# A change to a kernel

A Trainium2 kernel in raw Bass. Each change is traced through the code before it is run; then its result is given, and at the end why.

## The inputs

The reference program's inputs, by name, type and shape:

~~~text
L0_attn_x: float32 [2, 2048, 512]
L0_attn_norm_scale: float32 [512]
L0_attn_in_proj_w: float32 [512, 2312]
L0_attn_conv_weight: float32 [4, 1024]
L0_attn_conv_bias: float32 [1024]
L0_attn_A_log: float32 [8]
L0_attn_dt_bias: float32 [8]
L0_attn_D: float32 [1024]
L0_attn_out_proj_w: float32 [1024, 512]
L0_ffn_router_w: float32 [64, 512]
L0_ffn_router_bias: float32 [64]
L0_ffn_gate_w: float32 [64, 128, 512]
L0_ffn_up_w: float32 [64, 128, 512]
L0_ffn_down_w: float32 [64, 512, 128]
L0_ffn_sh_gate_w: float32 [2, 512, 512]
L0_ffn_sh_up_w: float32 [2, 512, 512]
L0_ffn_sh_down_w: float32 [2, 512, 512]
~~~

## The kernel

This version passes the check below. Parts that the changes do not touch are left out, as marked.

~~~python
from contextlib import ExitStack
import concourse.bass as bass
from concourse import mybir
ALU = mybir.AluOpType
ACT = mybir.ActivationFunctionType
F32 = mybir.dt.float32
F32R = mybir.dt.float32r
BF16 = mybir.dt.bfloat16
U32 = mybir.dt.uint32
AX_X = mybir.AxisListType.X
P = 128
BATCH, SEQ, D = 2, 2048, 512
T = BATCH * SEQ
KD = D // P
E, K, F, CAP = 64, 4, 128, 64
SLOTS = E * CAP
ROW = D + 2 * K + 1
# ... lines 18 to 22 left out
BR = 512
NR = T // BR
TR = BR // P
BS = 256
NS = T // BS
TS = BS // P
# ... lines 29 to 35 left out
EU = 3
EY = 5
EW = KD * 2 * F + D
PAIR_UNIT = (NR + 1) * UN + 3
LATE = NR + 1 + XB
# ... lines 41 to 44 left out
OWN = ["late_loaded", "x_stored", "added", "merged", "merged_near", "slots_cleared", "acc_cleared", "last_read"] + [
    f"rows_sent{u}" for u in range(HR)]
DI, NH, DS, CONV = 1024, 8, 128, 4
HP = DI // NH
CI = DI // P
BM = 256
NM = T // BM
TM = BM // P
XM = 3
LO_AT = 32
CR = LO_AT + NH
PROJ = 2 * DI + NH + 2 * DS
SPLIT_COL = NH + 6 * P
# ... lines 58 to 74 left out
class Region:
    def __init__(self, nc, tag, first):
        self.nc, self.tag, self.next = nc, tag, first
    def __call__(self, name, shape, dt=F32, like=None, past=0):
# ... lines 79 to 83 left out
        at = self.next
        self.next += (size + 31) // 32 * 32
        return self.nc.alloc_sbuf_tensor_at(f"{self.tag}_{name}", shape, dt, offset=at)
# ... lines 87 to 98 left out
def make_constants(nc, c, pool):
    built = c.built
    g = nc.gpsimd
    g.memset(c.ones[:], 1.0).then_inc(built, 1)
# ... lines 103 to 107 left out
    g.memset(c.picks[:], 0.0).then_inc(built, 1)
# ... lines 109 to 113 left out
    g.affine_select(out=c.upto[:], in_=c.ones[:], compare_op=ALU.is_ge, fill=0.0, base=0,
                    pattern=[[1, P]], channel_multiplier=-1).then_inc(built, 1)
    g.affine_select(out=c.before[:], in_=c.ones[:], compare_op=ALU.is_ge, fill=0.0, base=-1,
# ... lines 117 to 119 left out
    g.affine_select(out=c.picks[:], in_=c.picks[:], compare_op=ALU.not_equal, fill=1.0, base=0,
# ... lines 121 to 124 left out
    g.affine_select(out=c.picks[:], in_=c.picks[:], compare_op=ALU.not_equal, fill=1.0, base=-LO_AT,
# ... lines 126 to 132 left out
    g.tensor_copy(c.ones_bf[:], c.ones[:]).then_inc(built, 1)
# ... lines 134 to 136 left out
def ffn(nc, tag, c, sems, src, acc, xg, turned, shw, routw, routb, ew, first_token, clear_slots, merge_all, prior=None):
# ... lines 138 to 146 left out
    with ExitStack() as ctx:
# ... lines 148 to 150 left out
        f.follow, f.sems = None, {}
# ... lines 152 to 154 left out
        sb = Region(nc, tag, c.first_byte)
        w_hi, w_lo = sb("w_hi", [P, SHW], F32R), sb("w_lo", [P, SHW], F32R)
        w_at, gap = c.first_byte, LINE - 64
        sb = Region(nc, tag, c.first_byte + SHARED_AT)
        hts_hi, hts_lo = [None, None], [None, None]
        hts_hi[0], hts_lo[0] = sb("hts_hi0", [P, KD, BS], F32R, w_at, gap), sb("hts_lo0", [P, KD, BS], F32R, w_at, gap)
        sb = Region(nc, tag, c.first_byte + HS_AT)
# ... lines 162 to 174 left out
        htr_hi, htr_lo = rt("htr_hi", [P, 2, BR], F32R, w_at), rt("htr_lo", [P, 2, BR], F32R, w_at)
        logit_t = rt("logit_t", [P, BR])
# ... lines 177 to 188 left out
        rows = [ex(f"rows{u}", [P, ROW]) for u in range(EU)]
# ... lines 190 to 226 left out
        added, merged, merged_near, last_read = sem("added"), sem("merged"), sem("merged_near"), sem("last_read")
        LAST_READ = 32 if merge_all else 16
# ... lines 229 to 237 left out
        norms = lambda at: at // TS + 1 if at < TR else at // TR + 2
# ... lines 239 to 256 left out
        def sends_block(g):
            b, p = divmod(g, POS)
            return b - 1 if p == 2 and NR < b - 1 < NS - 3 else None
        pair_added, block_added, n = {}, {}, 0
        for g in range(NS * POS):
            b, q = sends_block(g), begins(g)
            if b is not None:
                n += 1
                block_added[b] = 16 * n
# ... lines 266 to 269 left out
        block_added[NS - 3] = ALL_ADDED + 16
        block_added[NS - 2] = ALL_ADDED + 32
        def sync(sp):
# ... lines 273 to 277 left out
            def load_pair(q):
                u = q % EU
                if q < EU:
                    for v in range(HR):
                        sp.wait_ge(rows_sent[v], 16 * TR * K * len(range(v, NR, HR)))
# ... lines 283 to 287 left out
                sp.dma_start(rows[u][:], xg_q[q]).then_inc(rows_loaded[u], 16)
# ... lines 289 to 313 left out
            def load_router():
                sp.dma_start(r_raw, routw.rearrange("p (k e) -> p k e", k=KD)).then_inc(small_loaded, 16)
                sp.dma_start(rbias[:], routb.to_broadcast([P, E])).then_inc(small_loaded, 16)
# ... lines 317 to 331 left out
            def program():
# ... lines 333 to 344 left out
                    load_xs(1)
                for b in range(NS):
                    if b + 1 < NR:
                        sp.wait_ge(hr_ready, (b + 1) * TR)
                        if b == 0 and not prior:
                            sp.wait_ge(hs_mid, TS)
                        sp.dma_start(xr[:], src_r[b + 1]).then_inc(xr_loaded, 16)
                    if b < NR:
                        store_turned(b, 0)
                    if 1 <= b <= NR + 1:
                        sp.wait_ge(acc_ready, b * TS)
                        sp.dma_start(acc_s[b - 1], xs[:, (b - 1) % XB, :, :]).then_inc(x_stored, 16)
                    if b < NR:
                        for k in range(1, KD):
                            store_turned(b, k)
                    if b + 1 in FROM_MEMORY:
                        load_turned(b + 1)
                    for g in range(b * POS, (b + 1) * POS):
                        q = begins(g)
                        if q and q - 1 + EU < PAIRS:
                            load_pair(q - 1 + EU)
                        if g == b * POS + 6 and b + 2 < LATE:
                            load_xs(b + 2)
                        if g == b * POS + 6 and b == NR + 1:
                            for q in range(EU):
                                load_pair(q)
                if f.follow:
                    f.follow.sp.early()
                for j in range(TS):
                    sp.wait_ge(acc_ready, (NS - 1) * TS + j + 1)
                    sp.dma_start(acc_s[NS - 1][:, j, :], xs[:, (NS - 1) % XB, j, :]).then_inc(x_stored, 16)
                sp.wait_ge(x_stored, 16 * (NR + 1 + TS))
            part = Names()
            part.early, part.program = early, program
            return part
        def gpsimd(pool):
            g_ = nc.gpsimd
            def inv_std(r):
                for at, n in [(0, TS), (TS, TS)] if r == 0 else [(r * TR, TR)]:
                    pool.wait_ge(var_ready, norms(at))
                    g_.tensor_tensor(rstd[:, at:at + n], var_eps[:, at:at + n], c.neg_half[:, 0:n],
                                     ALU.pow).then_inc(rstd_ready, 1)
            def send_rows(r, first, count):
                if first == 0:
                    wait_apart(c, g_, (slots_cleared, 16 if clear_slots else 0), (slot_ready, r + 1))
                for at in range(first, first + count):
                    j = at // K
                    g_.indirect_dma_start(
                        out=xg, out_offset=bass.IndirectOffsetOnAxis(ap=slot_now[r % HR][:, at:at + 1], axis=0),
                        in_=hr[r % HR][:, j, :], in_offset=None, bounds_check=SLOTS - 1,
                        oob_is_err=False).then_inc(rows_sent[r % HR], 16)
            def clear_acc(i):
                first = (NR + 1) * BS
                n = (2 * HALF - first) // (CLEARS * P)
                at = first + i * n * P
                pool.dma_start(acc[at:at + n * P, :].rearrange("(p a) d -> p a d", p=P),
                               zeros[:, 0:D].unsqueeze(1).to_broadcast([P, n, D])).then_inc(acc_cleared, 16)
            def add_block(b, before):
                pool.wait_ge(acc_ready, (b + 1) * TS)
                if before:
                    pool.wait_ge(added, before)
                pool.dma_start(acc_s[b], xs[:, b % XB, :, :], accum_op=ALU.add).then_inc(added, 16)
            def add_pair(q, before):
                wait_apart(c, g_, (y_ready, q + 1), (row_no_ready, q + 1), (added, before))
                g_.indirect_dma_start(
                    out=acc, out_offset=bass.IndirectOffsetOnAxis(ap=row_no[:, q:q + 1], axis=0),
                    in_=y[q % EY][:], in_offset=None, bounds_check=2 * HALF - 1, oob_is_err=True,
                    compute_op=ALU.add).then_inc(added, 16)
            def merge(first, rows, done):
                pool.dma_start(acc[first:first + rows, :], acc[HALF + first:HALF + first + rows, :], accum_op=ALU.add,
                               max_dma_last_dim=8192).then_inc(done, 16)
            def early():
                inv_std(0)
            def program():
# ... lines 419 to 422 left out
                if clear_slots:
                    n = SLOTS // P
                    pool.wait_ge(w_lo_done, PIECES)
                    pool.dma_start(xg.rearrange("(p a) d -> p (a d)", p=P).rearrange("p (n m) -> p n m", n=n),
                                   zeros[:, :].unsqueeze(1).to_broadcast([P, n, ROW])).then_inc(slots_cleared, 16)
                inv_std(1)
                for b in range(1, NR + 2):
                    for u in range(UN):
                        for half, full in enumerate((gate_full, up_full)):
# ... lines 432 to 435 left out
                            if u >= UN // 2 and b <= NR:
                                pool.wait_ge(full, b * UN + u + 1)
                                send_rows(b - 1, 2 * (n - UN), 2)
                        if u == UN // 2 - 1 and b + 1 < NR:
                            inv_std(b + 1)
                    if b <= CLEARS:
                        clear_acc(b - 1)
                pool.wait_ge(acc_cleared, 16 * CLEARS)
                pool.wait_ge(x_stored, 16 * (NR + 1))
                before, freed = 0, None
                for g in range(NS * POS):
                    b, q = sends_block(g), begins(g)
                    if b is not None:
                        add_block(b, before)
                        before, freed = block_added[b], b + XB
                    if q:
                        add_pair(q - 1, before)
                        before = pair_added[q - 1]
                        if freed:
                            wait(pool, late_loaded, 16 * (freed - LATE))
                            pool.dma_start(xs[:, freed % XB, :, :], src_s[freed]).then_inc(late_loaded, 16)
                            freed = None
                pool.wait_ge(added, ALL_ADDED)
                if f.follow:
                    f.follow.pool.first()
                add_block(NS - 3, ALL_ADDED)
                pool.wait_ge(hs_mid, own(NS - 1) * TS)
                last = xs[:, (NS - 1) % XB, :, :]
                pool.dma_start(last, acc_s[NS - 1], accum_op=ALU.add).then_inc(last_read, 16)
                if merge_all:
                    merge((NS - 2) * BS, BS, merged_near)
                    pool.wait_ge(last_read, 16)
                    pool.dma_start(last, odd_s[NS - 1], accum_op=ALU.add).then_inc(last_read, 16)
                    for i in range(NR - 2):
                        merge(i * BR, BR, merged)
                    pool.wait_ge(added, block_added[NS - 3])
                    merge((NR - 2) * BR, BR, merged)
                    pool.wait_ge(merged_near, 16)
                add_block(NS - 2, ALL_ADDED)
                if f.follow:
                    f.follow.pool.early()
                pool.wait_ge(added, block_added[NS - 2])
                if merge_all:
                    pool.wait_ge(merged, 16 * (NR - 1))
            part = Names()
            part.early, part.program = early, program
            return part
        def scalar(act):
            a = nc.scalar
            def split(o):
                i = order[o]
                act.wait_ge(piece_loaded[slot_of[o]], 16 * uses(o))
                if prior and o == 3:
                    act.wait_ge(prior.out_full, NM * TM)
                a.activation(w_hi[:, i * PIECE:(i + 1) * PIECE], stage[slot_of[o]], ACT.Copy).then_inc(w_hi_done, 1)
            def normed(b):
                rows_of = xs[:, b % XB, :, :]
                if b == 0 and not prior:
                    rows_of = xr
                else:
                    act.wait_ge(*loaded(b))
                act.wait_ge(mean_ready, norms(b * TS))
                act.wait_ge(rstd_ready, norms(b * TS))
                wait(act, ts_full, 2 * own(b) - 2)
                for j in range(TS):
                    at = b * TS + j
                    a.activation(hs[:, j, :], rows_of[:, j, :], ACT.Identity,
                                 bias=neg_mean[:, at:at + 1]).then_inc(hs_mid, 1)
                for j in range(TS):
                    at = b * TS + j
                    act.wait_ge(hs_mid, own(b) * TS - TS + j + 1)
                    a.activation(hs[:, j, :], hs[:, j, :], ACT.Identity,
                                 scale=rstd[:, at:at + 1]).then_inc(hs_ready, 1)
            def turned_s(b, half):
                act.wait_ge(ts_full, 2 * own(b) - 1 + half)
                a.activation(hts_hi[b % 2][:, 2 * half:2 * half + 2, :], turned_in(b, half)[:, :, :], ACT.Copy).then_inc(hts_hi_ready, 1)
# ... lines 512 to 516 left out
            def product_hi(i):
# ... lines 518 to 520 left out
                a.activation(act_hi[:, i % 2, :, :], prod[:, i % 2, :, :], ACT.Copy).then_inc(act_hi_ready, 1)
            def turned_r(r, k):
# ... lines 523 to 528 left out
                a.activation(htr_hi[:, k % 2, :], p_x0[:], ACT.Copy).then_inc(htr_hi_ready, 1)
            def turn_logits(r):
# ... lines 531 to 534 left out
                a.activation(logit_t[:], p_x1[:], ACT.Copy).then_inc(logit_t_ready, 1)
# ... lines 536 to 538 left out
            def rows_out(q):
                act.wait_ge(xt_full, q + 1)
                a.activation(xt[:, q % 2, :, :], p_x0[:, :].rearrange("p (k t) -> p k t", k=KD), ACT.Copy).then_inc(xt_ready, 1)
# ... lines 542 to 546 left out
            def expert_out(q):
                act.wait_ge(y_full, q + 1)
                if q >= EY:
                    act.wait_ge(added, pair_added[q - EY])
                a.activation(y[q % EY][:], p_x2[:], ACT.Copy).then_inc(y_ready, 1)
# ... lines 552 to 571 left out
            def program():
# ... lines 573 to 581 left out
                a.activation(r_both[:, :, 0, :], r_view, ACT.Copy).then_inc(r_split, 1)
                for b in range(NS):
                    for u in range(UN):
                        i, g = b * UN + u, b * POS + 3 * u
                        routes, turns = b < NR, b + 1 < NS and b + 1 not in FROM_MEMORY
# ... lines 587 to 614 left out
                        if f.follow and b == NS - 1:
                            f.follow.act.early(u)
# ... lines 617 to 619 left out
        def tensor(pe):
# ... lines 621 to 703 left out
            def turn_rows(q):
                pe.wait_ge(rows_loaded[q % EU], 16 * (q // EU + 1))
                wait(pe, xt_ready, q)
                for k in range(KD):
                    mm = t.matmul(p_x0[:, k * P:(k + 1) * P], rows[q % EU][:, k * P:(k + 1) * P], c.ident[:],
# ... lines 709 to 752 left out
            def program():
# ... lines 754 to 757 left out
                for b in range(NS):
                    for u in range(UN):
                        i, g = b * UN + u, b * POS + 3 * u
                        routes, turns = b < NR, b + 1 < NS and b + 1 not in FROM_MEMORY
# ... lines 762 to 791 left out
                        if f.follow and b == NS - 1:
                            f.follow.pe.early(u)
                down(NS * UN - 1)
# ... lines 795 to 797 left out
        def vector(dve):
# ... lines 799 to 828 left out
            def norm_apply(r):
# ... lines 830 to 832 left out
                for j in range(TR):
                    at = r * TR + j
                    v.tensor_scalar(hr[u][:, j, 0:D], xr[:, j, :], mv[:, at, 0:1], rstd[:, at:at + 1],
# ... lines 836 to 841 left out
            def choose_best(r):
# ... lines 843 to 847 left out
                v.tensor_tensor(biased[:], p_logit, rbias[:].unsqueeze(1).to_broadcast([P, TR, E]), ALU.add)
                link(v.tensor_reduce(top_logit[:], p_logit, AX_X, ALU.max))
                v.tensor_tensor(expo[:], p_logit, top_logit[:].unsqueeze(2).to_broadcast([P, TR, E]),
# ... lines 851 to 858 left out
            def mark_chosen(r):
                link(v.tensor_tensor(
                    onehot[:].rearrange("p j k e -> p (j k) e"),
                    c.expert_no[:].unsqueeze(1).to_broadcast([P, TR * K, E]),
                    choice[:].rearrange("p j k -> p (j k)").unsqueeze(2).to_broadcast([P, TR * K, E]),
                    ALU.is_equal))
                with nc.allow_low_precision(reason="a sum of zeros and at most one 1"):
                    v.tensor_reduce(chosen[:], onehot[:].rearrange("p j k e -> p j e k"), AX_X,
                                    ALU.add).then_inc(chosen_ready, 1)
            def assign_slots(r):
# ... lines 869 to 873 left out
                link(v.tensor_tensor(picked[:], onehot[:], place[:].unsqueeze(2).to_broadcast([P, TR, K, E]), ALU.mult))
# ... lines 875 to 879 left out
            def assign_weights(r):
                u = r % HR
                dve.wait_ge(expo_ready, r + 1)
                link(v.tensor_tensor(picked[:], onehot[:], expo[:].unsqueeze(2).to_broadcast([P, TR, K, E]), ALU.mult))
# ... lines 884 to 886 left out
                v.tensor_tensor(hr[u][:, :, R_WEIGHT:R_WEIGHT + K], weight[:],
                                wsum[:].unsqueeze(2).to_broadcast([P, TR, K]), ALU.mult).then_inc(slot_ready, 1)
# ... lines 889 to 903 left out
            def finish(b):
                dve.wait_ge(down_done, (b + 1) * UN)
                dve.wait_ge(*loaded(b))
                if b == NS - 1:
# ... lines 908 to 911 left out
            def know(q):
                u = q % EU
                token = rows[u][:, R_TOKEN:R_TOKEN + 1]
# ... lines 915 to 917 left out
                link(v.scalar_tensor_tensor(hit[:], rows[u][:, R_SLOT:R_SLOT + K], c.slot_no[:, q:q + 1],
                                            rows[u][:, R_WEIGHT:R_WEIGHT + K], ALU.is_equal, ALU.mult))
# ... lines 920 to 955 left out
            def program():
# ... lines 957 to 969 left out
                for b in range(NS):
                    for u in range(UN):
                        i, g = b * UN + u, b * POS + 3 * u
                        routes, turns = b < NR, b + 1 < NS and b + 1 not in FROM_MEMORY
                        if routes and u == 0 and b > 0:
                            norm_apply(b)
                        if u == 0 and 1 <= b <= NR:
                            assign_slots(b - 1)
                        if u == 1 and 1 <= b <= NR:
                            assign_weights(b - 1)
                            if b == NR:
# ... lines 981 to 1001 left out
                        if b + 1 < NR and u == 1:
# ... lines 1003 to 1010 left out
                        if f.follow and b == NS - 1:
                            f.follow.dve.early(u)
                finish(NS - 1)
# ... lines 1014 to 1016 left out
        f.sp, f.pool, f.act, f.pe, f.dve = (
            sync(nc.sync), gpsimd(nc.gpsimd), scalar(nc.scalar), tensor(nc.tensor), vector(nc.vector))
        f.up_full, f.down_done, f.acc_ready, f.added, f.ts_full, f.act_hi_ready, f.y_full = (
            up_full, down_done, acc_ready, added, ts_full, act_hi_ready, y_full)
        f.TURNED = 2 * own(NS - 1)
        f.BEFORE_LAST_ADDED, f.ALL_ADDED = block_added[NS - 2], ALL_ADDED
        return f
def mamba(nc, c, s, src, dst, ins, prior):
# ... lines 1025 to 1032 left out
    STAGES = 4
    SLOT_OF = [0, 1, 2, 3, 0, 1, 2, 3, 2, 0, 1, 0, 1, 0]
    UPFRONT = IN_PIECES - 1
    SSM_PIECE, GATE_PIECE = 2, 2 + CI // 2
    HALO = CONV - 1
    CLEARED = len([name for name in prior.sems if name not in OWN])
    JOBS = 5 + 2 * CI
    J_DT, J_C, J_B, J_TOK, J_CUM = 0, 1, 2, 3, 6
    J_SSM = [4, 5, 7, 8, 9, 10, 11, 12]
    J_GATE = list(range(13, 21))
    IN_X, IN_Y = [J_GATE[2], J_GATE[3]], [None, J_GATE[4]]
    RING = [job for job in range(JOBS) if job not in IN_X + IN_Y]
    with ExitStack() as ctx:
        def ps(name, shape, dt=F32):
            return ctx.enter_context(nc.psum_tensor(f"m_{name}", shape, dt))
        def sem(name):
            return s(f"m_{name}")
        sb = Region(nc, "m", c.first_byte + ROUTED_AT)
        w_at, gap = c.first_byte, LINE - 64
        wi_a = (sb("wi_a_hi", [P, KD, SPLIT_COL - NH], F32R, w_at), sb("wi_a_lo", [P, KD, SPLIT_COL - NH], F32R, w_at))
        w_dt = sb("w_dt", [P, KD, CR], F32R)
        h, bt = sb("h", [P, TM, D]), sb("bt", [P, BM])
        ht_hi, ht_lo = sb("ht_hi", [P, KD, BM], F32R, w_at, gap), sb("ht_lo", [P, KD, BM], F32R, w_at, gap)
        sb.next += (w_at - sb.next) % LINE
        both, x = Region(nc, "m", sb.next), [None] * XM
        stage = [sb("stage0", [P, KD * 2 * P]), sb("stage1", [P, KD * 2 * P])]
        y_hi, y_lo = [both("y_hi0", [P, CI, P], F32R)], [both("y_lo0", [P, CI, P], F32R)]
        nscale, convw, convb, dskip = sb("nscale", [P, KD]), sb("convw", [P, CI, CONV]), sb("convb", [P, CI]), sb("dskip", [P, CI])
        dtb, a_neg = sb("dtb", [P, NH]), sb("a_neg", [P, NH])
        assert sb.next <= prior.pairs_end
        x[0], ct = sb("x0", [P, TM, D]), sb("ct", [P, BM])
        early = sb.next
        dtt = sb("dtt", [CR, BM])
        cum_t = Region(nc, "m", early)("cum_t", [NH, BM])
        tok = sb("tok", [P, TM * P + TM * NH])
        btok = tok[:, 0:TM * P].rearrange("p (j n) -> p j n", j=TM)
        dtraw = tok[:, TM * P:]
        dtv, nabs, dt, la = sb("dtv", [P, TM, NH]), sb("nabs", [P, TM, NH]), sb("dt", [P, TM, NH]), sb("la", [P, TM, NH])
        stats, mv = sb("stats", [P, TM, 6]), sb("mv", [P, TM, 2])
        var2, inv2 = sb("var2", [P, 2, TM]), sb("inv2", [P, 2, TM])
        one_inv, mean_inv = sb("one_inv", [P, TM]), sb("mean_inv", [P, TM])
        cum_rows = sb("cum_rows", [CR, BM], F32R)
        cb = sb("cb", [P, TM, P])
        cum = sb("cum", [P, 2, TM, NH])
        pick = sb("pick", [CR, NH], F32R)
        to_end, etot = sb("to_end", [P, TM, NH]), sb("etot", [P, TM, NH])
        state_dec = sb("state_dec", [P, NH, HP])
        sb = Region(nc, "m", c.first_byte)
        wi_b_hi = sb("wi_b_hi", [P, B_PIECES, KD, 2 * P], F32R)
        wo_hi = sb("wo_hi", [P, CI, D], F32R)
        both = Region(nc, "m", sb.next)
        gate = sb("gate", [P, CI, BM])
        y_hi.append(both("y_hi1", [P, CI, P], F32R))
        y_lo.append(both("y_lo1", [P, CI, P], F32R))
        wi_b = wi_b_hi, sb("wi_b_lo", [P, B_PIECES, KD, 2 * P], F32R)
        wo_lo = sb("wo_lo", [P, CI, D], F32R)
        xt = sb("xt", [P, CI, BM])
        sb = Region(nc, "m", c.first_byte + SHARED_AT)
        both = Region(nc, "m", sb.next)
        ssm = sb("ssm", [P, CI, HALO + BM])
        stage += [both("stage2", [P, KD * 2 * P]), both("stage3", [P, KD * 2 * P])]
        sb = Region(nc, "m", c.first_byte + HS_AT)
        x[2], x[1] = sb("x2", [P, TM, D]), sb("x1", [P, TM, D])
        cdec_both = sb("cdec", [P, TM, NH, P])
        decay_both = sb("decay", [P, TM, NH, P])
        cdec, decay = [cdec_both[:, j, :, :] for j in range(TM)], [decay_both[:, j, :, :] for j in range(TM)]
        xdt_both = sb("xdt", [P, TM, NH, HP])
        xdt = [xdt_both[:, j, :, :] for j in range(TM)]
        xs, state = sb("xs", [P, NH, HP]), sb("state", [P, NH, HP])
        def wi(first, n):
            if first == DT0:
                return w_dt[:, :, 0:NH], w_dt[:, :, LO_AT:CR]
            if first < SPLIT_COL:
                return [part[:, :, first - NH:first - NH + n] for part in wi_a]
            i, at = divmod(first - SPLIT_COL, 2 * P)
            return [part[:, i, :, at:at + n] for part in wi_b]
        p_x, p_y, p_cr, p_ab = (ps(name, [P, 2, 512]) for name in ("p_x", "p_y", "p_cr", "p_ab"))
# ... lines 1110 to 1115 left out
        wide = lambda t: t[:, :, :].rearrange("p b (h q) -> p (b h) q", q=BM)
        HH = NH // 2
# ... lines 1118 to 1128 left out
        pick_ready, cum_t_ready, cum_hi_ready, cum_lo_ready = (
            sem("pick_ready"), sem("cum_t_ready"), sem("cum_hi_ready"), sem("cum_lo_ready"))
# ... lines 1131 to 1141 left out
        def piece(i):
            at = stage[SLOT_OF[i]]
            if i < IN_PIECES:
                first, n = sum(IN_WIDTHS[:i]), IN_WIDTHS[i]
                hi, lo = wi(first, n)
                return ins["winp"][:, KD * first:KD * (first + n)], KD * n, [
                    (at[:, k * n:(k + 1) * n], hi[:, k, :], lo[:, k, :], nscale[:, k:k + 1]) for k in range(KD)]
            cols = slice((i - IN_PIECES) * OUTC, (i - IN_PIECES + 1) * OUTC)
            return ins["wout"][:, cols], OUTC, [(at[:, 0:OUTC], flat(wo_hi)[:, cols], flat(wo_lo)[:, cols], None)]
# ... lines 1151 to 1153 left out
        def sync(sp):
            def load_piece(i):
                if i == 2:
                    sp.wait_ge(prior.up_full, (NS - 1) * UN)
# ... lines 1158 to 1161 left out
            def early():
# ... lines 1163 to 1166 left out
                sp.dma_start(dtb[:], ins["dtb"].to_broadcast([P, NH])).then_inc(small_loaded, 16)
                sp.dma_start(a_neg[:], ins["alog"].to_broadcast([P, NH])).then_inc(small_loaded, 16)
                for i in range(STAGES):
                    load_piece(i)
                sp.wait_ge(prior.added, prior.ALL_ADDED)
# ... lines 1172 to 1175 left out
            def program():
# ... lines 1177 to 1179 left out
                sp.wait_ge(prior.added, prior.BEFORE_LAST_ADDED)
                for n in range(NM):
# ... lines 1182 to 1187 left out
                    if n == NM - 2:
                        sp.wait_ge(cleared, CLEARED)
                        phase.follow.sp.early()
# ... lines 1191 to 1195 left out
        def gpsimd(pool):
# ... lines 1197 to 1213 left out
            def block_(n):
                def decay_state(j):
                    pool.wait_ge(etot_ready, n * TM + j + 1)
                    pool.wait_ge(state_ready, n * TM + j + 1)
                    g.tensor_tensor(state_dec[:], state[:], etot[:, j, :].unsqueeze(2).to_broadcast([P, NH, HP]),
                                    ALU.mult).then_inc(state_dec_ready, 1)
                def decay_inputs(j):
# ... lines 1221 to 1223 left out
                    g.tensor_tensor(xs[:], xdt[j][:], to_end[:, j, :].unsqueeze(2).to_broadcast([P, NH, HP]),
                                    ALU.mult).then_inc(xs_ready, 1)
                decay_state(0)
                for i in range(2):
                    pool.wait_ge(cdec_exp, n * 2 + i + 1)
                    part = cdec_both[:, :, i * HH:(i + 1) * HH, :]
                    g.tensor_tensor(part, part, ct[:, :].rearrange("p (j t) -> p j t", j=TM).unsqueeze(2).to_broadcast(
# ... lines 1231 to 1235 left out
                else:
                    phase.follow.pool.early()
# ... lines 1238 to 1245 left out
                inv_std(0)
            def program():
                add_odd(1)
                for n in range(NM):
                    if n == 4:
                        clear_prior()
                    block_(n)
            part = Names()
            part.first, part.early, part.program = first, early, program
            return part
        def scalar(act):
            a = nc.scalar
            def split(i):
                act.wait_ge(piece_loaded[SLOT_OF[i]], 16 * uses(i))
                for at, hi, _, scale in piece(i)[2]:
                    ins_ = a.activation(hi, at, ACT.Identity if scale is not None else ACT.Copy,
                                        **({"scale": scale} if scale is not None else {}))
                ins_.then_inc(w_hi_done, 1)
            def turned(n):
                for r in range(2):
                    act.wait_ge(t_full, n * 2 + r + 1)
                    a.activation(ht_hi[:, 2 * r:2 * r + 2, :], p_cr[:, r, :].rearrange("p (k t) -> p k t", k=2),
                                 ACT.Copy).then_inc(ht_hi_ready, 1)
            def copy_job(n, job, out, rows=P):
                act.wait_ge(ab_full, n * JOBS + job + 1)
                cols = out.free_size()
                part = ab_of(job)[0:rows, 0:cols]
                a.activation(out, part if len(out.shape) == 2 else part.rearrange("p (j q) -> p j q", j=out.shape[1]),
                             ACT.Copy).then_inc(ab_free, 1)
            def head(n):
                wait(act, cum_lo_ready, n)
                copy_job(n, J_DT, dtt[:, :], CR)
                wait(act, cdec_ready, n * TM)
                copy_job(n, J_C, ct[:, :])
                copy_job(n, J_B, bt[:, :])
            def tokens_out(n):
                wait(act, s_full, n * TM)
                copy_job(n, J_TOK, tok[:, :])
            def softplus(n):
                act.wait_ge(nabs_ready, n + 1)
                a.activation(nabs[:], nabs[:], ACT.Exp).then_inc(soft_exp, 1)
                act.wait_ge(soft_exp, n + 1)
                a.activation(nabs[:], nabs[:], ACT.Ln, bias=c.ones[:, 0:1]).then_inc(soft_ready, 1)
            def block_(n):
                def ssm_job(m):
                    act.wait_ge(ab_full, n * JOBS + J_SSM[m] + 1)
                    if m == 0:
                        act.wait_ge(halo_ready, n + 1)
                        wait(act, y_ready, n * TM)
                    a.activation(xt[:, m, :], ab_of(J_SSM[m])[:, 0:BM], ACT.Identity,
                                 bias=convb[:, m:m + 1], scale=convw[:, m, HALO:CONV]).then_inc(tap_ready, 1)
                    a.activation(ssm[:, m, HALO:], ab_of(J_SSM[m])[:, 0:BM], ACT.Copy).then_inc(ab_free, 1)
                    if is_(n, 0) and UPFRONT + m < N_PIECES:
                        split(UPFRONT + m)
                ssm_job(0)
                ssm_job(1)
                wait(act, diff_ready, n * (TM * NH))
                act.wait_ge(ab_full, n * JOBS + J_CUM + 1)
                wait(act, cum_lo_ready, n)
                a.activation(cum_t[:], ab_of(J_CUM)[0:NH, BM:2 * BM], ACT.Copy).then_inc(cum_t_ready, 1)
                copy_job(n, J_CUM, cum[:, :, :, :].rearrange("p a j h -> p (a j h)"))
                act.wait_ge(cum_t_ready, n + 1)
                wait(act, cr_full, n * TM)
                a.activation(cum_rows[0:NH, :], cum_t[:], ACT.Copy).then_inc(cum_hi_ready, 1)
# ... lines 1310 to 1315 left out
                def carried(i):
                    wait_apart(c, a, (cr_full, n * 2 + i + 1), (y_full, n * TM))
                    for j in range(TM):
                        bias = {"bias": c.cut[:, n:n + 1]} if j == 0 else {}
                        ins_ = a.activation(cdec[j][:, i * HH:(i + 1) * HH, :], wide(p_cr)[:, :, j * P:(j + 1) * P],
# ... lines 1321 to 1330 left out
                def gate_job(m):
                    if m == 0:
                        wait(act, out_full, n * TM)
                    copy_job(n, J_GATE[m], gate[:, m, :])
# ... lines 1335 to 1351 left out
                if is_(n, NM - 1):
                    act.wait_ge(cleared, CLEARED)
                    phase.follow.act.early(0)
# ... lines 1355 to 1359 left out
                else:
                    phase.follow.act.early(1)
                for j in range(TM):
                    more = j == 1 and n + 1 < NM
                    if more:
                        tokens_out(n + 1)
                    act.wait_ge(y_gated, n * TM + j + 1)
                    if j == 0 and n > 0:
                        act.wait_ge(out_full, n * TM - 1)
                    a.activation(y_hi[j][:], xt[:, :, j * P:(j + 1) * P], ACT.Copy).then_inc(y_hi_ready, 1)
                    if more:
                        softplus(n + 1)
                if is_(n, NM - 1):
                    phase.follow.act.early(2)
            def early(u):
                if u == 0:
                    act.wait_ge(small_loaded, 96)
                    a.activation(a_neg[:], a_neg[:], ACT.Exp).then_inc(a_exp, 1)
                    a.activation(w_dt[:, :, NH:LO_AT], c.ones[:, 0:LO_AT - NH].unsqueeze(1).to_broadcast([P, KD, LO_AT - NH]),
                                 ACT.Copy, scale=0.0).then_inc(gap_set, 1)
                    split(0)
                    split(1)
                    split(2)
                if u == 1:
                    split(3)
                    freed(0)
                    split(4)
                    split(5)
                if u == 2:
                    freed(1)
                    split(6)
                    split(7)
                if u == 3:
                    turned(0)
                    freed(2)
                    split(8)
                    a.activation(cum_rows[:].rearrange("p (j t) -> p j t", j=TM),
                                 c.ones[0:CR, :].unsqueeze(1).to_broadcast([CR, TM, P]), ACT.Copy, scale=0.0)
                    a.activation(pick[:], c.picks[0:CR, :], ACT.Copy).then_inc(pick_ready, 1)
            def freed(u):
                act.wait_ge(prior.up_full, (NS - 1) * UN + u + 1)
            def program():
                head(0)
                tokens_out(0)
                softplus(0)
                act.wait_ge(prior.down_done, NS * UN)
                act.wait_ge(prior.added, prior.BEFORE_LAST_ADDED)
                for n in range(NM):
                    block_(n)
            part = Names()
            part.early, part.program = early, program
            return part
        def tensor(pe):
            t = nc.tensor
            def three(out, l_hi, l_lo, r_hi_, r_lo_, first, last):
                t.matmul(out, l_hi, r_hi_, start=first, stop=False)
                t.matmul(out, l_hi, r_lo_, start=False, stop=False)
                return t.matmul(out, l_lo, r_hi_, start=False, stop=last)
            def turn(n):
                pe.wait_ge(h_ready, n * TM + TM)
                wait(pe, diff_ready, n * (TM * NH))
                for k in range(KD):
                    for j in range(TM):
                        mm = t.matmul(p_cr[:, k // 2, (k % 2) * BM + j * P:(k % 2) * BM + (j + 1) * P],
                                      h[:, j, k * P:(k + 1) * P], c.ident[:], is_transpose=True,
                                      start=True, stop=True)
                    if k % 2:
                        mm.then_inc(t_full, 1)
            def ab(n, job):
                if job in IN_X:
                    wait(pe, out_ready, n * TM)
                elif job in IN_Y:
                    wait(pe, y_read, n * TM)
                else:
                    at = RING.index(job)
                    before = n * JOBS + RING[at - 2] - (JOBS if at < 2 else 0)
                    if before >= 0:
                        pe.wait_ge(ab_free, before + 1)
                return ab_of(job)
            def project_dt(n):
                if is_(n, 0):
                    pe.wait_ge(w_lo_done, 1)
                    pe.wait_ge(gap_set, 1)
                out = ab(n, J_DT)[0:CR, 0:BM]
                for k in range(KD):
                    for part in (ht_hi, ht_lo):
                        mm = t.matmul(out, w_dt[:, k, :], part[:, k, :], start=(k == 0 and part is ht_hi),
                                      stop=(k == KD - 1 and part is ht_lo))
                mm.then_inc(ab_full, 1)
            def project(n, job, col):
                if is_(n, 0):
                    pe.wait_ge(w_lo_done, (col - NH) // (2 * P) + 2)
                out = ab(n, job)[:, 0:BM]
                hi, lo = wi(col, P)
                for k in range(KD):
                    mm = three(out, hi[:, k, :], lo[:, k, :],
                               ht_hi[:, k, :], ht_lo[:, k, :], k == 0, k == KD - 1)
                mm.then_inc(ab_full, 1)
            def to_tokens(n):
                pe.wait_ge(ab_free, n * JOBS + J_B + 1)
                out = ab(n, J_TOK)
                for j in range(TM):
                    at = TM * P + j * NH
                    t.matmul(out[:, at:at + NH], dtt[:, j * P:(j + 1) * P], c.picks[0:CR, :], start=True, stop=True)
                for j in range(TM):
                    mm = t.matmul(out[:, j * P:(j + 1) * P], bt[:, j * P:(j + 1) * P], c.ident[:],
                                  is_transpose=True, start=True, stop=True)
                mm.then_inc(ab_full, 1)
            def cumulate(n):
                pe.wait_ge(la_ready, n + 1)
                out = ab(n, J_CUM)
                for i, m in enumerate((c.upto, c.ones)):
                    t.matmul(out[:, i * TM * NH:(i + 1) * TM * NH], m[:],
                             la[:, :, :].rearrange("p j h -> p (j h)"), start=True, stop=True)
                for j in range(TM):
                    mm = t.matmul(out[0:NH, BM + j * P:BM + (j + 1) * P], la[:, j, :], c.upto[:], start=True, stop=True)
                mm.then_inc(ab_full, 1)
            def b_by_c(n):
                if n == 0:
                    pe.wait_ge(prior.acc_ready, NS * TS)
                wait(pe, y_read, n * TM)
                for j in range(TM):
                    tokens = slice(j * P, (j + 1) * P)
                    mm = t.matmul(p_y[:, 0, tokens], bt[:, tokens], ct[:, tokens], start=True, stop=True)
                mm.then_inc(cb_full, 1)
            def spread(n, i):
                if i == 0:
                    pe.wait_ge(state_ready, n * TM + 1)
                    pe.wait_ge(pick_ready, 1)
                    pe.wait_ge(cum_lo_ready, n + 1)
                else:
                    pe.wait_ge(diff_ready, (n * 2 + i) * NH)
                for at in range(HH):
                    hd = i * HH + at
                    mm = t.matmul(wide(p_cr)[:, at, :], pick[:, hd:hd + 1].to_broadcast([CR, P]),
                                  cum_rows[:, :], start=True, stop=True)
                mm.then_inc(cr_full, 1)
            def x_to_tokens(n, j):
                pe.wait_ge(xt_ready, n * 2 + 2)
                if j == 0:
                    wait(pe, out_ready, n * TM)
                    pe.wait_ge(ab_free, n * JOBS + J_GATE[3] + 1)
                else:
                    pe.wait_ge(xdt_half, n + 1)
                for m in range(CI):
                    if j == 1 and m == CI // 2:
                        pe.wait_ge(xdt_ready, n * TM + 1)
                    mm = t.matmul(heads(p_x)[:, m, :], xt[:, m, j * P:(j + 1) * P], c.ident[:],
                                  is_transpose=True, start=True, stop=True)
                mm.then_inc(xtr_full, 1)
            def y_product(n, j):
                pe.wait_ge(xdt_ready, n * TM + j + 1)
                pe.wait_ge(decay_ready, n * TM + j + 1)
                pe.wait_ge(cdec_ready, n * 2 + 2)
                pe.wait_ge(state_ready, n * TM + j + 1)
                if j == 0:
                    pe.wait_ge(ab_free, n * JOBS + J_GATE[4] + 1)
                    pe.wait_ge(cb_ready, n + 1)
                wait(pe, y_read, n * TM + j)
                for hd in range(NH):
                    out = heads(p_y)[:, hd, :]
                    t.matmul(out, xdt[j][:, hd, :], decay[j][:, hd, :], start=True, stop=False)
                    mm = t.matmul(out, state[:, hd, :], cdec[j][:, hd, :], start=False, stop=True)
                mm.then_inc(y_full, 1)
            def state_product(n, j):
                pe.wait_ge(xs_ready, n * TM + j + 1)
# ... lines 1526 to 1531 left out
                for b in range(2):
                    mm = t.matmul(p_cr[:, b, :], btok[:, j, :],
# ... lines 1534 to 1551 left out
            def block_(n):
# ... lines 1553 to 1580 left out
                else:
                    pe.wait_ge(cleared, CLEARED)
                    phase.follow.pe.early(0)
                    y_product(n, 1)
                    phase.follow.pe.early(1)
# ... lines 1586 to 1598 left out
        def vector(dve):
# ... lines 1600 to 1605 left out
            def split(i):
                dve.wait_ge(w_hi_done, i + 1)
                for at, hi, lo, scale in piece(i)[2]:
                    if scale is not None:
                        ins_ = v.scalar_tensor_tensor(lo, at, scale, hi.bitcast(F32), ALU.mult, ALU.subtract)
                    else:
                        ins_ = v.tensor_tensor(lo, at, hi.bitcast(F32), ALU.subtract)
# ... lines 1613 to 1646 left out
            def turned(n):
                for r in range(2):
                    dve.wait_ge(ht_hi_ready, n * 2 + r + 1)
                    v.tensor_tensor(ht_lo[:, 2 * r:2 * r + 2, :], p_cr[:, r, :].rearrange("p (k t) -> p k t", k=2),
                                    ht_hi[:, 2 * r:2 * r + 2, :].bitcast(F32), ALU.subtract).then_inc(ht_ready, 1)
            def time_steps(n):
                dve.wait_ge(ab_free, n * JOBS + J_TOK + 1)
                link(v.tensor_tensor(dtv[:], dtraw.rearrange("p (j h) -> p j h", j=TM),
                                     dtb[:].unsqueeze(1).to_broadcast([P, TM, NH]), ALU.add))
                v.scalar_tensor_tensor(nabs[:], dtv[:], -1.0, dtv[:], ALU.mult, ALU.min).then_inc(nabs_ready, 1)
            def decay_steps(n):
# ... lines 1658 to 1660 left out
                v.tensor_tensor(la[:], dt[:], a_neg[:].unsqueeze(1).to_broadcast([P, TM, NH]),
# ... lines 1662 to 1666 left out
            def cum_lo(n):
                dve.wait_ge(cum_hi_ready, n + 1)
                v.tensor_tensor(cum_rows[LO_AT:CR, :], cum_t[:], cum_rows[0:NH, :].bitcast(F32),
                                ALU.subtract).then_inc(cum_lo_ready, 1)
            def mask_cb(n):
                dve.wait_ge(cb_full, n + 1)
                v.tensor_tensor(cb[:], p_y[:, 0, 0:TM * P].rearrange("p (j t) -> p j t", j=TM),
                                c.upto[:].unsqueeze(1).to_broadcast([P, TM, P]), ALU.mult).then_inc(cb_ready, 1)
            def differences(n, i):
                dve.wait_ge(cdec_exp, n * 2 + i + 1)
                dve.wait_ge(y_full, n * TM)
                for at in range(HH):
                    hd = i * HH + at
                    for j in range(TM):
                        v.tensor_scalar(decay[j][:, hd, :], wide(p_cr)[:, at, j * P:(j + 1) * P], cum[:, 0, j, hd:hd + 1],
                                        0.0, ALU.subtract, ALU.min).then_inc(diff_ready, 1)
            def by_cb(n, j):
                dve.wait_ge(cb_ready, n + 1)
                dve.wait_ge(decay_exp, n * 2 + 2)
                v.tensor_tensor(decay[j][:], decay[j][:], cb[:, j, :].unsqueeze(1).to_broadcast([P, NH, P]),
                                ALU.mult).then_inc(decay_ready, 1)
            def convolve(n, m):
                dve.wait_ge(ab_free, n * JOBS + J_SSM[m] + 1)
                for i in range(HALO):
                    ins_ = v.scalar_tensor_tensor(xt[:, m, :], ssm[:, m, i:i + BM], convw[:, m, i:i + 1],
# ... lines 1692 to 1697 left out
            def times_dt(n, j):
# ... lines 1699 to 1704 left out
                for part in parts:
                    ins_ = v.tensor_tensor(xdt[j][:, part, :], heads(p_x)[:, part, :],
                                           dt[:, j, part].unsqueeze(2).to_broadcast([P, NH // len(parts), HP]), ALU.mult)
# ... lines 1708 to 1726 left out
            def add_state(n, j):
                dve.wait_ge(s_full, n * TM + j + 1)
                dve.wait_ge(state_dec_ready, n * TM + j + 1)
                v.tensor_tensor(state[:], state_dec[:], heads(p_cr), ALU.add).then_inc(state_ready, 1)
# ... lines 1731 to 1754 left out
            def program():
                dve.wait_ge(prior.down_done, NS * UN)
                dve.wait_ge(prior.act_hi_ready, NS * UN)
# ... lines 1758 to 1762 left out
                for n in range(NM):
# ... lines 1764 to 1783 left out
                    if more:
                        dve.wait_ge(conv_ready, n * CI + CI)
                        v.tensor_scalar(ssm[:, :, 0:HALO], ssm[:, :, BM:BM + HALO], c.keep[:, n + 1:n + 2], None,
                                        ALU.mult).then_inc(halo_ready, 1)
                        norm_apply(n + 1)
                    else:
                        dve.wait_ge(cleared, CLEARED)
                        phase.follow.dve.early(0)
# ... lines 1792 to 1803 left out
                    else:
                        add_state(n, 0)
                        phase.follow.dve.early(1)
# ... lines 1807 to 1816 left out
                    else:
                        phase.follow.dve.early(2)
# ... lines 1819 to 1823 left out
        phase.sp, phase.pool, phase.act, phase.pe, phase.dve = (
            sync(nc.sync), gpsimd(nc.gpsimd), scalar(nc.scalar), tensor(nc.tensor), vector(nc.vector))
# ... lines 1826 to 1830 left out
def build(nc, ins, out):
    with ExitStack() as ctx:
        def sb(name, shape, dt=F32):
            return ctx.enter_context(nc.sbuf_tensor(name, shape, dt))
        c = Names()
        c.ones, c.ident, c.upto = sb("ones", [P, P]), sb("ident", [P, P]), sb("upto", [P, P])
        c.before, c.ones_bf = sb("before", [P, P], BF16), sb("ones_bf", [P, P], BF16)
# ... lines 1838 to 1841 left out
        c.picks = sb("picks", [P, NH])
# ... lines 1843 to 1845 left out
        turned = nc.dram_tensor("turned_rows", (NS, P, 2, KD * BS), F32).ap()
# ... lines 1847 to 1850 left out
        with Phase(nc) as s:
            first = ffn(nc, "a", c, s, ins["x"], after_ffn, xg, turned, *weights, 0, True, False)
            state_space = first.follow = mamba(nc, c, s, after_ffn, after_mamba, ins, first)
            own = {name: s(f"{name}_b") for name in OWN}
            second = state_space.follow = ffn(nc, "b", c, lambda name: own.get(name, first.sems[name]), after_mamba, out,
# ... lines 1856 to 1924 left out
~~~

## The check

Each version is built for the chip and then run in the instruction-level simulator with its race detector on. The run must end, and the outputs must be finite and agree with the reference within bounds. A version can fail by a data race, a semaphore race, a deadlock, NaN or inf, wrong values, a read of memory that it has not written, or a refusal by the build. The simulator fills memory that was never written with NaN and refuses most reads of bytes that still belong to an earlier tile. The race detector takes semaphore waits and drains, with what follows from them, as order. Queue order serves between TensorE's matmuls and transposes, except in the row-tile case below; on another engine it does not order a compute instruction's write after an earlier compute instruction's read, whatever the distance. It also counts as data races, when nothing orders them, two engines on one PSUM bank and 32-partition quadrant, reads included; two matmuls from different row tiles of one tiling mode into one bank and quadrant; and two Pool instructions in which different Q7 cores both read or both write the same 16 partitions, the cores being counted from each operand's start partition. A wait on an engine's compute instruction covers its earlier compute instructions. Most reads of SBUF or PSUM bytes last written under another tensor's name are refused, padding included.

## Change 1, to the kernel above

~~~diff
--- before.py
+++ after.py
@@ -1062,7 +1062,7 @@
         assert sb.next <= prior.pairs_end
         x[0], ct = sb("x0", [P, TM, D]), sb("ct", [P, BM])
         early = sb.next
-        dtt = sb("dtt", [CR, BM])
+        dtt = sb("dtt", [P, BM])
         cum_t = Region(nc, "m", early)("cum_t", [NH, BM])
         tok = sb("tok", [P, TM * P + TM * NH])
         btok = tok[:, 0:TM * P].rearrange("p (j n) -> p j n", j=TM)
@@ -1071,10 +1071,10 @@
         stats, mv = sb("stats", [P, TM, 6]), sb("mv", [P, TM, 2])
         var2, inv2 = sb("var2", [P, 2, TM]), sb("inv2", [P, 2, TM])
         one_inv, mean_inv = sb("one_inv", [P, TM]), sb("mean_inv", [P, TM])
-        cum_rows = sb("cum_rows", [CR, BM], F32R)
+        cum_rows = sb("cum_rows", [P, BM], F32R)
         cb = sb("cb", [P, TM, P])
         cum = sb("cum", [P, 2, TM, NH])
-        pick = sb("pick", [CR, NH], F32R)
+        pick = sb("pick", [P, NH], F32R)
         to_end, etot = sb("to_end", [P, TM, NH]), sb("etot", [P, TM, NH])
         state_dec = sb("state_dec", [P, NH, HP])
         sb = Region(nc, "m", c.first_byte)
@@ -1274,7 +1274,7 @@
                              ACT.Copy).then_inc(ab_free, 1)
             def head(n):
                 wait(act, cum_lo_ready, n)
-                copy_job(n, J_DT, dtt[:, :], CR)
+                copy_job(n, J_DT, dtt[0:CR, :], CR)
                 wait(act, cdec_ready, n * TM)
                 copy_job(n, J_C, ct[:, :])
                 copy_job(n, J_B, bt[:, :])
@@ -1393,9 +1393,10 @@
                     turned(0)
                     freed(2)
                     split(8)
-                    a.activation(cum_rows[:].rearrange("p (j t) -> p j t", j=TM),
-                                 c.ones[0:CR, :].unsqueeze(1).to_broadcast([CR, TM, P]), ACT.Copy, scale=0.0)
-                    a.activation(pick[:], c.picks[0:CR, :], ACT.Copy).then_inc(pick_ready, 1)
+                    for rows in (dtt, cum_rows):
+                        a.activation(rows[:].rearrange("p (j t) -> p j t", j=TM),
+                                     c.ones[:, :].unsqueeze(1).to_broadcast([P, TM, P]), ACT.Copy, scale=0.0)
+                    a.activation(pick[:], c.picks[:, :], ACT.Copy).then_inc(pick_ready, 1)
             def freed(u):
                 act.wait_ge(prior.up_full, (NS - 1) * UN + u + 1)
             def program():
@@ -1460,7 +1461,7 @@
                 out = ab(n, J_TOK)
                 for j in range(TM):
                     at = TM * P + j * NH
-                    t.matmul(out[:, at:at + NH], dtt[:, j * P:(j + 1) * P], c.picks[0:CR, :], start=True, stop=True)
+                    t.matmul(out[:, at:at + NH], dtt[:, j * P:(j + 1) * P], c.picks[:, :], start=True, stop=True)
                 for j in range(TM):
                     mm = t.matmul(out[:, j * P:(j + 1) * P], bt[:, j * P:(j + 1) * P], c.ident[:],
                                   is_transpose=True, start=True, stop=True)
@@ -1472,7 +1473,8 @@
                     t.matmul(out[:, i * TM * NH:(i + 1) * TM * NH], m[:],
                              la[:, :, :].rearrange("p j h -> p (j h)"), start=True, stop=True)
                 for j in range(TM):
-                    mm = t.matmul(out[0:NH, BM + j * P:BM + (j + 1) * P], la[:, j, :], c.upto[:], start=True, stop=True)
+                    mm = t.matmul(out[:, BM + j * P:BM + (j + 1) * P],
+                                  la[:, j, :].unsqueeze(1).to_broadcast([P, P // NH, NH]), c.upto[:], start=True, stop=True)
                 mm.then_inc(ab_full, 1)
             def b_by_c(n):
                 if n == 0:
@@ -1491,7 +1493,7 @@
                     pe.wait_ge(diff_ready, (n * 2 + i) * NH)
                 for at in range(HH):
                     hd = i * HH + at
-                    mm = t.matmul(wide(p_cr)[:, at, :], pick[:, hd:hd + 1].to_broadcast([CR, P]),
+                    mm = t.matmul(wide(p_cr)[:, at, :], pick[:, hd:hd + 1].to_broadcast([P, P]),
                                   cum_rows[:, :], start=True, stop=True)
                 mm.then_inc(cr_full, 1)
             def x_to_tokens(n, j):
~~~

### Trace

1. The hunks in order.
- `dtt` goes from `[CR, BM]` to `[P, BM]`. CR = 32 + 8 = 40.
- `cum_rows` and `pick` go from 40 to 128 partitions.
- `head` now writes `dtt[0:CR, :]`.
- ACT `early(3)` zeroes all of `dtt` and `cum_rows`, and copies all of `c.picks` into `pick`.
- `to_tokens` contracts 128 rows of `dtt` and `c.picks`.
- `cumulate` gives `la[:, j, :]` a 16-fold broadcast, and its output takes 128 partitions at columns 256 to 511 of the J_CUM job.
- `spread` contracts 128 rows of `pick` and `cum_rows`.

2. Space. `Region` hands out a byte offset per partition, advancing by `(size + 31) // 32 * 32`. `dtt` is BM * 4 = 1024 bytes at 40 or at 128 partitions, `cum_rows` the same, and `pick` is 32 bytes. If the size line (left out) counts free bytes, as a per-partition offset must, no later offset moves. No sum is needed.

3. Values in `spread`. Do rows 40 to 127 hold numbers? `cum_rows` gets `ACT.Copy` of ones with `scale=0.0`, so zero everywhere. Rows 0 to 7 are then written by ACT and rows 32 to 39 by DVE `cum_lo`. `c.picks` is memset to 0.0 over 128 partitions, and the fills land at p = e and p = e + 32. Rows 40 to 127 of `pick` are therefore zero. For hd = 5 the product selects row 5 plus row 37, as before. PE waits `pick_ready` 1 and `cum_lo_ready` n+1; the first covers the earlier ACT writes of `cum_rows`. The sums are unchanged.

4. Values in `to_tokens`. For n = 0, rows 0 to 39 of `dtt` come from `head(0)` and rows 40 to 127 from the zeroing. PE waits `ab_free` for J_B, which ACT increments after both. For n = 1, does the alias `cum_t` spoil the rows? `cum_t` is `Region(nc, "m", early)("cum_t", [NH, BM])`, on the bytes of `dtt` in partitions 0 to 7 only. `head(1)` rewrites `dtt[0:40]` before the read, while rows 40 to 127 still bear the name `dtt`. The same holds in a middle block and at n = NM-1. No read under a foreign name follows from these lines.

5. `cumulate`. The stationary operand is `[P, 16, 8]` with a zero step in its middle dimension, 128 columns of fp32 in all, within the 128 columns of the array. The output is `[128, 128]`: j = 0 at columns 256 to 383, j = 1 at 384 to 511, all in one 512-column bank. Output partition p holds head p % 8, so rows 0 to 7 are the old values, and `cum_t` is copied from `[0:NH, BM:2 * BM]`. `start=True` clears written bits over the bank, not data, and no group there is left accumulating. The Trainium skill's PSUM page states that clearing rule. The broadcast keeps dim 0 as the partition step. `ab(n, J_CUM)` waits for the ring entry two earlier to be released, and that release is per job, so the wider partition range is covered.

6. Operands of the new activation. `rows[:]` viewed as `[P, 2, 128]` matches `c.ones[:, :].unsqueeze(1).to_broadcast([P, TM, P])`, with BM = 256. Both are SBUF operands of ScalarE, legal at start partition 0. `c.ones` was written by GpSimd long before.

7. Who else touches the `dtt` bytes? The previous phase's tensors there are in lines left out. `early(3)` writes them after `turned(0)` and `freed(2)`, somewhat earlier than `head(0)` did. Whether an old reader is still live cannot be settled from print.

8. A new pair exists on ACT itself. `early(3)` writes `dtt` partitions 0 to 127, and `head(0)` writes `dtt[0:40]`. Nothing consumes the first write of rows 0 to 39 in between. Does a semaphore order the two? ACT's remaining instructions after the zeroing of `dtt` are the zeroing of `cum_rows`, then `pick` with `.then_inc(pick_ready, 1)`. Next comes `program()`, whose first line is `head(0)`. Its waits are `wait(act, cum_lo_ready, 0)`, which is void, and `act.wait_ge(ab_full, 1)`.

9. Follow `ab_full` = 1 back. PE's `project_dt(0)` waits `w_lo_done` 1, `gap_set` 1 and whatever its caller waits for `ht_lo`. `gap_set` is from ACT `early(0)`. `w_lo_done` 1 follows `w_hi_done` 1, from `split(0)`. `ht_ready` follows `ht_hi_ready` from `turned(0)`, which precedes the `dtt` zeroing in the queue. Even `split(8)` precedes it. To cover the zeroing without a drain, some engine must wait for an ACT increment issued at or after it. The only one before `head(0)` is `pick_ready`, and the printed waiter of `pick_ready` is `spread`, which also needs `cum_lo_ready` 1 and so runs much later.

10. Could the previous phase's ACT program add an increment after `early(3)`? Its call closes the loop at `f.follow.act.early(u)`, and three lines are left out, exactly the length of the `part = Names()` ending seen in `sync` and `gpsimd`. No ordering increment is visible there.

11. Contrast with `cum_rows`, also zeroed in `early(3)` and rewritten by ACT. Before that rewrite stands `act.wait_ge(cum_t_ready, n + 1)`, an increment from a later ACT instruction, which covers the zeroing. `dtt` has no such wait.

12. Does ACT queue order suffice? The skill's PSUM page calls ScalarE's queue strict FIFO, and that concerns issue. The checker takes waits and drains as order and grants queue order to TensorE. Two overlapping ACT writes, with no wait between them, remain unordered by that standard on every schedule, although values would probably come out right.

13. Weighing: arithmetic, PSUM placement, names and initialisation hold. The fault standing is the write-after-write on `dtt[0:40]` between `early(3)` and `head(0)`. The doubts are a covering wait in an unprinted line and how the detector treats same-queue writes. The forecast is a data race, reported near the start of the state-space phase.

Verdict before the run: it fails with a data race (chance of passing: 35 in 100).

### Result

The version was refused by the build.

~~~text
AssertionError: matmul: the stationary operand (lhsT) lowers to [[16, 128], [0, 16], [1, 8]], which must be a [K, M] pattern with exactly one free dimension (got 3 dims including the partition dim); slice or rearrange lhsT so its free dims merge (the compiler back end: "RHS AP can only have one free dimension")
  line 1877, in _: part.pe.program()
  line 1596, in program: block_(n)
  line 1559, in block_: cumulate(n)
  line 1476, in cumulate: mm = t.matmul(out[:, BM + j * P:BM + (j + 1) * P],
~~~

## Trying a fix

The message refuses the lhsT of `cumulate`: `[[16, 128], [0, 16], [1, 8]]`. The first pair is the partition dimension, a row of TM * NH = 16 elements. The change's `.unsqueeze(1).to_broadcast([P, P // NH, NH])` adds the pair `[0, 16]` before `[1, 8]`; a zero step followed by eight unit steps cannot merge into one stride, and only one free dimension is allowed. The repair must supply the columns in one free dimension. `la` holds no 128-column copy, and a new one would rest on an unprinted space total; only rows 0 to 7 are read into `cum_t`, so this one matmul returns to `[0:NH]`. The printed broadcast in `spread` has one free dimension. Separately, step 8's unordered ACT rewrite of `dtt[0:CR]` gets a wait on `pick_ready`.

~~~diff
--- before.py
+++ after.py
@@ -1401,4 +1401,5 @@
                 act.wait_ge(prior.up_full, (NS - 1) * UN + u + 1)
             def program():
+                act.wait_ge(pick_ready, 1)
                 head(0)
                 tokens_out(0)
@@ -1474,6 +1475,5 @@
                              la[:, :, :].rearrange("p j h -> p (j h)"), start=True, stop=True)
                 for j in range(TM):
-                    mm = t.matmul(out[:, BM + j * P:BM + (j + 1) * P],
-                                  la[:, j, :].unsqueeze(1).to_broadcast([P, P // NH, NH]), c.upto[:], start=True, stop=True)
+                    mm = t.matmul(out[0:NH, BM + j * P:BM + (j + 1) * P], la[:, j, :], c.upto[:], start=True, stop=True)
                 mm.then_inc(ab_full, 1)
             def b_by_c(n):
~~~

The stationary operand becomes `[[16, 128], [1, 8]]`, a form that the kernel built before. The new wait is met by ACT's own `early(3)`, queued before `program`, and orders both zeroings before `head(0)`, so it cannot deadlock. The wider `dtt`, `cum_rows` and `pick` stay. The remaining risk is a previous tensor still in use on the `dtt` bytes when `early(3)` zeroes them, which rests on unprinted lines; the neighbouring early write of `cum_rows` makes that less likely. Chance of passing: 77 in 100.

The patched version passed the check.

The run confirms that `la[:, j, :]` lets the build finish and that the check accepts the whole patch; it was not run on a chip. The patch cures the fault for the check. It gives up the 128-partition output in `cumulate`; a 128-column copy of `la`, if space allows, would keep it. The wait on `pick_ready` was never tested alone, so its need is unproven and it may add more order than needed.

## Why change 1 failed

The deciding rule comes from the message: a matmul's stationary operand must be a `[K, M]` pattern with exactly one free dimension, so its free pairs have to merge into one step and count. Before the change the slice `la[:, j, :]` was a single run of NH elements beside the partition dimension, and that protected the line.

On a chip. The build refuses this version, so no program exists and nothing reaches a chip.

The trace in hindsight. Step 5 went wrong. It passed the operand on its column total and its partition step, and assumed that a stationary operand may have two free dimensions. Writing out its step and count pairs would have shown that they do not merge.

Step 13 missed the refusal and named the wrong outcome. Steps 8 to 13 lead to a forecast of a race on `dtt[0:CR]` between the zeroing and `head(0)`. No run tested it: the build stopped first, and the patched version puts a wait between the two writes. Step 12 rests on the check's text that takes waits and drains as order, though that text names no write after a write. Step 10 guessed at unprinted lines. The doubt of step 7 is settled for the check, since the patched version still zeroes `dtt` in `early(3)` and passes. Steps 2, 3 and 6 stand.

To carry over. When a change broadcasts or reshapes a matmul's stationary operand, write out its step and count pairs and check that the free ones merge into a single pair; a column total of 128 does not show that.
